# First full version of a two-layer pre-norm GNN kernel: gathers, one-hot segment sums over 128-node windows, and hand-written semaphores on five engines

A Trainium2 kernel in raw Bass, reviewed for correctness before it was run.

## The reference

~~~python
import numpy as np
import jax
import jax.numpy as jnp
def _softmax(x, axis=-1):
    return jax.nn.softmax(x, axis=axis)
def _gelu(x):
    return jax.nn.gelu(x, approximate=True)
def _silu(x):
    return jax.nn.silu(x)
def _sigmoid(x):
    return jax.nn.sigmoid(x)
def _layernorm(x, axis=-1, eps=1e-05):
    m = jnp.mean(x, axis=axis, keepdims=True)
    v = jnp.var(x, axis=axis, keepdims=True)
    return (x - m) / jnp.sqrt(v + eps)
def _scatter_add(tgt, idx, src, axis=0):
    return tgt.at[idx].add(src)
def _segment_sum(src, seg, n):
    return jax.ops.segment_sum(src, seg, n)
kernel_name = 'mk_gnn_preln_d2_gnn_r8_87165e'
def setup_inputs(seed: int=0):
    np.random.seed(seed)
    _w = jnp.asarray
    def _rec_inputs():
        import jax
        import jax.numpy as jnp
        _gk = jax.random.key(seed)
        x = -0.0001006 + 1 * jax.random.normal(jax.random.fold_in(_gk, 1), (6250, 96), jnp.float32)
        src = jax.random.randint(jax.random.fold_in(_gk, 2), (200000,), 0, 6250, jnp.int32)
        dst = jnp.minimum((6250 * jax.random.uniform(jax.random.fold_in(_gk, 3), (200000,)) ** 2.0).astype(jnp.int32), 49999)
        _o = jnp.argsort(dst, stable=True)
        src = src[_o]
        dst = dst[_o]
        edge_attr_96 = 5.93493e-05 + 1.00006 * jax.random.normal(jax.random.fold_in(_gk, 12), (200000, 96), jnp.float32)
        return (x, src, dst, edge_attr_96)
    x, src, dst, edge_attr_96 = _rec_inputs()
    def _L0_gnn_setup():
        import jax, jax.numpy as jnp
        import numpy as np
        N_NODES = 6250
        N_EDGES = 100000
        NIN = 96
        NOUT = 96
        key = jax.random.key(seed)
        ks = jax.random.split(key, 10)
        s = 1.0 / np.sqrt(NIN)
        so = 1.0 / np.sqrt(NOUT)
        return {'x': jax.random.normal(ks[0], (N_NODES, NIN), dtype=jnp.float32), 'edge_index': jax.random.randint(ks[1], (2, N_EDGES), 0, N_NODES, dtype=jnp.int64), 'edge_attr': jax.random.normal(ks[2], (N_EDGES, NIN), dtype=jnp.float32), 'W_edge': jax.random.uniform(ks[3], (NIN, NIN), jnp.float32, -s, s), 'b_edge': jax.random.uniform(ks[4], (NIN,), jnp.float32, -s, s), 'eps': jnp.zeros((), dtype=jnp.float32), 'W1': jax.random.uniform(ks[5], (NOUT, NIN), jnp.float32, -s, s), 'b1': jax.random.uniform(ks[6], (NOUT,), jnp.float32, -s, s), 'W2': jax.random.uniform(ks[7], (NOUT, NOUT), jnp.float32, -so, so), 'b2': jax.random.uniform(ks[8], (NOUT,), jnp.float32, -so, so)}
    _L0_gnn_all = _L0_gnn_setup()
    _L0_gnn_in = {k: v for k, v in _L0_gnn_all.items() if k in ('W_edge', 'b_edge', 'eps', 'W1', 'b1', 'W2', 'b2')}
    del _L0_gnn_all
    def _L1_gnn_setup():
        import jax, jax.numpy as jnp
        import numpy as np
        EPS = 1e-07
        BETA = 1.0
        key = jax.random.key(seed)
        k1, k2, k3, k4 = jax.random.split(key, 4)
        N, E, D_IN, D_OUT = (6250, 100000, 96, 96)
        feat = jax.random.normal(k1, (N, D_IN), dtype=jnp.float32)
        src = jax.random.randint(k2, (E,), 0, N, dtype=jnp.int32)
        dst = jax.random.randint(k3, (E,), 0, N, dtype=jnp.int32)
        W = jax.random.normal(k4, (D_IN, D_OUT), dtype=jnp.float32) / np.sqrt(D_IN)
        b = jnp.zeros((D_OUT,), dtype=jnp.float32)
        return {'feat': feat, 'src': src, 'dst': dst, 'W': W, 'b': b}
    _L1_gnn_all = _L1_gnn_setup()
    _L1_gnn_in = {k: v for k, v in _L1_gnn_all.items() if k in ('W', 'b')}
    del _L1_gnn_all
    return {'x': x, 'src': src, 'dst': dst, 'edge_attr_96': edge_attr_96, 'L0_gnn_W_edge': _L0_gnn_in['W_edge'], 'L0_gnn_b_edge': _L0_gnn_in['b_edge'], 'L0_gnn_eps': _L0_gnn_in['eps'], 'L0_gnn_W1': _L0_gnn_in['W1'], 'L0_gnn_b1': _L0_gnn_in['b1'], 'L0_gnn_W2': _L0_gnn_in['W2'], 'L0_gnn_b2': _L0_gnn_in['b2'], 'L1_gnn_W': _L1_gnn_in['W'], 'L1_gnn_b': _L1_gnn_in['b']}
def reference(x, src, dst, edge_attr_96, L0_gnn_W_edge, L0_gnn_b_edge, L0_gnn_eps, L0_gnn_W1, L0_gnn_b1, L0_gnn_W2, L0_gnn_b2, L1_gnn_W, L1_gnn_b):
    import jax
    import jax.numpy as jnp
    def _L0_gnn_ref(x, edge_index, edge_attr, W_edge, b_edge, eps, W1, b1, W2, b2):
        import jax, jax.numpy as jnp
        import numpy as np
        N_NODES = 6250
        N_EDGES = 100000
        NIN = 96
        NOUT = 96
        ea = edge_attr @ W_edge.T + b_edge
        src, dst = (edge_index[0], edge_index[1])
        msg = jax.nn.relu(x[src] + ea)
        aggr = jax.ops.segment_sum(msg, dst, num_segments=N_NODES)
        h = (1.0 + eps) * x + aggr
        h = jax.nn.relu(h @ W1.T + b1)
        return h @ W2.T + b2
    def _L1_gnn_ref(feat, src, dst, W, b):
        import jax, jax.numpy as jnp
        import numpy as np
        EPS = 1e-07
        BETA = 1.0
        N = feat.shape[0]
        m = jax.nn.relu(feat[src]) + EPS
        logits = BETA * m
        seg_max = jax.ops.segment_max(logits, dst, num_segments=N)
        ex = jnp.exp(logits - seg_max[dst])
        denom = jax.ops.segment_sum(ex, dst, num_segments=N)
        a = ex / denom[dst]
        msg = jax.ops.segment_sum(a * m, dst, num_segments=N)
        feats = feat + msg
        return feats @ W + b
    edge_index = jnp.stack([src, dst])
    h = jnp.maximum(_layernorm(x, axis=-1), 0.0)
    x = x + _L0_gnn_ref(h, edge_index, edge_attr_96, L0_gnn_W_edge, L0_gnn_b_edge, L0_gnn_eps, L0_gnn_W1, L0_gnn_b1, L0_gnn_W2, L0_gnn_b2)
    h = jnp.maximum(_layernorm(x, axis=-1), 0.0)
    x = x + _L1_gnn_ref(h, src, dst, L1_gnn_W, L1_gnn_b)
    return x
_drawn_inputs = setup_inputs
def setup_inputs(seed=0):
    import zlib
    import numpy as np
    out = dict(_drawn_inputs(seed))
    spreads = {'L1_gnn_b': (0.0, 0.434)}
    factors = {'L0_gnn_b1': 8.0, 'L0_gnn_b2': 4.791}
    for name, (base, spread) in spreads.items():
        noise = np.random.default_rng([zlib.crc32(name.encode()), seed]).standard_normal(out[name].shape)
        drawn = base * np.exp(spread * noise) if base else spread * noise
        out[name] = jnp.asarray(drawn.astype(out[name].dtype))
    for name, factor in factors.items():
        out[name] = (out[name] * factor).astype(out[name].dtype)
    return out
~~~

## The kernel

A first version; none has passed the check yet.

The kernel runs both graph layers in one launch. Node features stay in SBUF, a per-node table goes to DRAM, and each chunk of 1024 dst-sorted edges gathers its source rows by indirect DMA. A one-hot matmul turns each chunk into sums over a 128-node window, which VectorE adds into a transposed accumulator at a run-time offset, with a conditional loop for chunks that span more windows. Layer 1 stores `m*exp(m)` and `exp(m)` per node, so softmax aggregation becomes two segment sums and one division.

~~~python
from contextlib import ExitStack
import numpy as np
import concourse.bass as bass
from concourse import mybir
F32 = mybir.dt.float32
I32 = mybir.dt.int32
ALU = mybir.AluOpType
ACT = mybir.ActivationFunctionType
AX = mybir.AxisListType
P = 128
N = 6250
E = 200000
D = 96
NP = 125
NJ = N // NP
LN_EPS = 1e-5
MSG_EPS = 1e-7
T = 8
CE = T * P
NS = 4
NC = -(-E // (CE * NS)) * NS
HC = NC // 2
WIN = 128
WIN_LOG2 = 7
NW = N + 1 + WIN
MAXWIN = N // WIN + 2
JG = 5
NG = NJ // JG
UC = 250
TH = T // 2
def gnn_kernel(nc, x, src, dst, edge_t, w_edge_t, b_edge, eps, w1_t, b1, w2_t, b2, wg, bg, out):
    table0 = nc.dram_tensor("table0", (N, D), F32, kind="Internal").ap()
    table1 = nc.dram_tensor("table1", (N, 2 * D), F32, kind="Internal").ap()
    with ExitStack() as ctx:
        def sb(name, shape, dt=F32):
            return ctx.enter_context(nc.sbuf_tensor(name, shape, dt))
        def sem(name):
            return ctx.enter_context(nc.semaphore(name))
        xs = sb("xs", [NP, NJ, D])
        hs = sb("hs", [NP, NJ, D])
        acc = sb("acc", [D, 2, NW])
        h1t = sb("h1t", [D, N])
        rows = sb("rows", [P, NS, T, 2 * D])
        edges = sb("edges", [D, NS, CE])
        index = sb("index", [P, NS, T], I32)
        onehot = sb("onehot", [P, 2, T, WIN])
        onehot_x = sb("onehot_x", [P, T, WIN])
        dstf = sb("dstf", [P, NC * T])
        first_bc = sb("first_bc", [P, NC])
        first_x = sb("first_x", [P, 1])
        win_step = sb("win_step", [P, MAXWIN])
        iota_w = sb("iota_w", [P, WIN])
        ident = sb("ident", [P, P])
        upper = sb("upper", [P, P])
        ones = sb("ones", [P, P])
        iota_i = sb("iota_i", [P, P], I32)
        iota_d = sb("iota_d", [P, P], I32)
        step_i = sb("step_i", [P, MAXWIN], I32)
        span = sb("span", [P, 2, NC])
        ends = sb("ends", [HC, 2, 2])
        dspan = sb("dspan", [HC, 2])
        ispan = sb("ispan", [HC, 2], I32)
        more_i = sb("more_i", [HC, 2], I32)
        more = sb("more", [HC, 2])
        diag = sb("diag", [HC, 2, HC])
        meta = sb("meta", [1, NC, 3], I32)
        wet = sb("wet", [D, D])
        w1s = sb("w1s", [D, D])
        w2s = sb("w2s", [D, D])
        wgs = sb("wgs", [D, D])
        b1c = sb("b1c", [D, 1])
        epsc = sb("epsc", [D, 1])
        epsp = sb("epsp", [D, 1])
        bec = sb("bec", [NP, D])
        b2c = sb("b2c", [NP, D])
        bgc = sb("bgc", [NP, D])
        stat = sb("stat", [NP, 4, NJ])
        dsti = onehot[:, :, :, :].rearrange("p a b c -> p (a b c)").bitcast(I32)[:, 0:NC * T]
        rows_flat = rows[:, :, :, :].rearrange("p a b c -> p (a b c)")
        sq = rows_flat[0:NP, 0:NJ * D].rearrange("p (j d) -> p j d", d=D)
        HJ = NJ // 2
        stage = rows_flat[0:NP, 0:HJ * 2 * D].rearrange("p (j d) -> p j d", d=2 * D)
        uT = acc[:, 1, 0:N]
        ps = ctx.enter_context(nc.psum_tensor("ps", [P, 8, 512], F32))
        ea_ps = [ps[:, 2 * k:2 * k + 2, 0:TH * D] for k in range(2)]
        sum_ps = [ps[0:D, 4 + k, 0:2 * WIN] for k in range(2)]
        sumx_ps = ps[0:D, 6, 0:2 * WIN]
        x_in = sem("x_in")
        w_in = sem("w_in")
        dst_in = sem("dst_in")
        iota_ready = sem("iota_ready")
        const_ready = sem("const_ready")
        centered = sem("centered")
        squared = sem("squared")
        variance = sem("variance")
        deviation = sem("deviation")
        scaled = sem("scaled")
        features = sem("features")
        table_ready = sem("table_ready")
        table_out = sem("table_out")
        logit_ready = sem("logit_ready")
        exp_ready = sem("exp_ready")
        stage_ready = sem("stage_ready")
        stage_out = sem("stage_out")
        span_ready = sem("span_ready")
        span_turned = sem("span_turned")
        windows_ready = sem("windows_ready")
        meta_ps = sem("meta_ps")
        meta_ready = sem("meta_ready")
        epsp_ready = sem("epsp_ready")
        turned = sem("turned")
        turned_out = sem("turned_out")
        hidden_ps = sem("hidden_ps")
        hidden_out = sem("hidden_out")
        node_ps = sem("node_ps")
        node_out = sem("node_out")
        zeroed = sem("zeroed")
        update_ready = sem("update_ready")
        out_done = sem("out_done")
        vchain = sem("vchain")
        edges_in = [sem(f"edges_in{u}") for u in range(NS)]
        index_in = [sem(f"index_in{u}") for u in range(NS)]
        rows_in = [sem(f"rows_in{u}") for u in range(NS)]
        ea_done = sem("ea_done")
        add_done = sem("add_done")
        msg_done = sem("msg_done")
        onehot_done = sem("onehot_done")
        sum_done = sem("sum_done")
        acc_done = sem("acc_done")
        layer_summed = sem("layer_summed")
        x_first = [sem(f"x_first{l}") for l in range(2)]
        x_onehot = [sem(f"x_onehot{l}") for l in range(2)]
        x_sum = [sem(f"x_sum{l}") for l in range(2)]
        x_acc = [sem(f"x_acc{l}") for l in range(2)]
        def meta_of(engine, c, what, most):
            cell = meta[0:1, bass.ds(c, 1), what:what + 1].rearrange("a b c -> a (b c)")
            return engine.value_load(cell, min_val=0, max_val=most)
        def by_column(buf):
            return buf.rearrange("f (p j) -> f j p", j=NJ)
        t1 = table1.rearrange("(p j) d -> p j d", j=NJ)
        block = ctx.enter_context(nc.Block())
        @block.sync
        def _(sp):
            sp.dma_start(xs[:, :, :], x.rearrange("(p j) d -> p j d", j=NJ)).then_inc(x_in, 16)
            for buf, b in ((bec, b_edge), (b2c, b2), (bgc, bg)):
                sp.dma_start(buf[:, :], b.to_broadcast([NP, D])).then_inc(w_in, 16)
            for buf, w in ((wet, w_edge_t), (w1s, w1_t), (w2s, w2_t), (wgs, wg), (b1c, b1)):
                sp.dma_start(buf[:, :], w).then_inc(w_in, 16)
            sp.dma_start(epsc[:, :], eps.to_broadcast([D, 1])).then_inc(w_in, 16)
            sp.dma_start(dsti, dst).then_inc(dst_in, 16)
            sp.wait_ge(table_ready, 1)
            sp.dma_start(table0.rearrange("(p j) d -> p j d", j=NJ), sq).then_inc(table_out, 16)
            for layer in range(2):
                with sp.Fori(0, NC // NS) as i:
                    for u in range(NS):
                        c = i * NS + u
                        sp.wait_ge(rows_in[u], (i + layer * (NC // NS)) * (16 * T))
                        sp.dma_start(index[:, u, :], src[bass.ds(c, 1), :, :].rearrange("a p t -> (a p) t")
                                     ).then_inc(index_in[u], 16)
                        if layer == 0:
                            sp.wait_ge(ea_done, c + 1)
                            sp.dma_start(edges[:, u, :], edge_t[:, bass.ds(c * CE, CE)]
                                         ).then_inc(edges_in[u], 16)
                if layer == 0:
                    for half in range(2):
                        sp.wait_ge(stage_ready, half + 1)
                        sp.dma_start(t1[:, half * HJ:(half + 1) * HJ, :], stage).then_inc(stage_out, 16)
            sp.wait_ge(node_out, 2 * NG)
            sp.dma_start(out.rearrange("(p j) d -> p j d", j=NJ), xs[:, :, :]).then_inc(out_done, 16)
            sp.wait_ge(out_done, 16)
        @block.gpsimd
        def _(pool):
            nc.gpsimd.iota(iota_d[:, :], pattern=[[1, P]], base=0, channel_multiplier=-1).then_inc(iota_ready, 1)
            nc.gpsimd.iota(iota_i[:, :], pattern=[[1, P]], base=0, channel_multiplier=0).then_inc(iota_ready, 1)
            nc.gpsimd.iota(step_i[:, :], pattern=[[WIN, MAXWIN]], base=WIN,
                           channel_multiplier=0).then_inc(iota_ready, 1)
            for layer in range(2):
                if layer == 0:
                    pool.wait_ge(table_out, 16)
                else:
                    pool.wait_ge(stage_out, 32)
                width = (layer + 1) * D
                table = (table0, table1)[layer]
                with pool.Fori(0, NC // NS) as i:
                    for u in range(NS):
                        pool.wait_ge(sum_done, i * NS + (u + layer * NC + 2))
                        pool.wait_ge(index_in[u], (i + 1 + layer * (NC // NS)) * 16)
                        for t in range(T):
                            nc.gpsimd.indirect_dma_start(
                                out=rows[:, u, t, 0:width], out_offset=None, in_=table,
                                in_offset=bass.IndirectOffsetOnAxis(ap=index[:, u, t:t + 1], axis=0),
                            ).then_inc(rows_in[u], 16)
        @block.tensor
        def _(pe):
            pe.sem_inc(ea_done, NS)
            pe.sem_inc(sum_done, NS)
            def transposes(layer):
                pe.wait_ge(features, layer + 1)
                for g in range(NG):
                    if g >= 2:
                        pe.wait_ge(turned_out, layer * NG + g - 1)
                    for k in range(JG):
                        last = nc.tensor.transpose(
                            ps[0:D, 2 * (g % 2) + k // 4, (k % 4) * P:(k % 4) * P + NP],
                            hs[:, g * JG + k, :], ident[0:NP, 0:NP])
                    last.then_inc(turned, 1)
            def sums(layer, u, into, hot):
                for part in range(layer + 1):
                    lo = D if layer == 0 else part * D
                    for t in range(T):
                        last = nc.tensor.matmul(into[:, part * WIN:(part + 1) * WIN], rows[:, u, t, lo:lo + D],
                                                hot[:, t, :], start=(t == 0), stop=(t == T - 1))
                return last
            def edge_loop(layer):
                with pe.Fori(0, NC // NS) as i:
                    for u in range(NS):
                        c = i * NS + u
                        if layer == 0:
                            pe.wait_ge(edges_in[u], (i + 1) * 16)
                            pe.wait_ge(msg_done, c + 1)
                            for t in range(T):
                                last = nc.tensor.matmul(ea_ps[u % 2][:, t // TH, (t % TH) * D:(t % TH + 1) * D],
                                                        edges[:, u, t * P:(t + 1) * P], wet[:, :],
                                                        start=True, stop=True)
                            last.then_inc(ea_done, 1)
                            pe.wait_ge(msg_done, c + 3)
                        else:
                            pe.wait_ge(rows_in[u], (i + 1 + NC // NS) * (16 * T))
                        pe.wait_ge(onehot_done, c + (1 + layer * NC))
                        pe.wait_ge(acc_done, c + (1 + layer * NC))
                        sums(layer, u, sum_ps[u % 2], onehot[:, u % 2]).then_inc(sum_done, 1)
                        n = meta_of(pe, c, 1, MAXWIN)
                        with pe.If(n > 0):
                            before = meta_of(pe, c, 2, NC * MAXWIN)
                            with pe.Fori(0, n) as k:
                                pe.wait_ge(x_onehot[layer], before + k + 1)
                                sums(layer, u, sumx_ps, onehot_x[:, :, :]).then_inc(x_sum[layer], 1)
            def node_layer(ready, n_ready, inputs, weight, layer):
                pe.wait_ge(ready, n_ready)
                for g in range(NG):
                    if g >= 4:
                        pe.wait_ge(node_out, layer * NG + g - 3)
                    for k in range(JG):
                        last = nc.tensor.matmul(ps[0:NP, g % 4, k * D:(k + 1) * D],
                                                by_column(inputs)[:, g * JG + k, :], weight[:, :],
                                                start=True, stop=True)
                    last.then_inc(node_ps, 1)
            pe.wait_ge(const_ready, 1)
            transposes(0)
            pe.wait_ge(span_ready, 1)
            for q in range(2):
                for half in range(2):
                    last = nc.tensor.transpose(ps[0:HC, 6, (2 * q + half) * P:(2 * q + half + 1) * P],
                                               span[:, q, half * HC:(half + 1) * HC], ident[:, :])
            last.then_inc(span_turned, 1)
            pe.wait_ge(windows_ready, 1)
            for half in range(2):
                nc.tensor.matmul(ps[0:1, 7, half * HC:(half + 1) * HC], ends[:, 0, half:half + 1],
                                 ident[0:HC, 0:HC], start=True, stop=True)
                nc.tensor.matmul(ps[0:1, 7, NC + half * HC:NC + (half + 1) * HC], more[:, half:half + 1],
                                 ident[0:HC, 0:HC], start=True, stop=True)
            nc.tensor.matmul(ps[0:1, 5, 0:HC], more[:, 0:1], upper[0:HC, 0:HC], start=True, stop=True)
            nc.tensor.matmul(ps[0:1, 5, HC:NC], more[:, 0:1], ones[0:HC, 0:HC], start=True, stop=False)
            nc.tensor.matmul(ps[0:1, 5, HC:NC], more[:, 1:2], upper[0:HC, 0:HC], start=False, stop=True)
            nc.tensor.matmul(ps[:, 4, 0:NC], ones[0:HC, :], diag[:, :, :].rearrange("p a b -> p (a b)"),
                             start=True, stop=True).then_inc(meta_ps, 1)
            pe.wait_ge(w_in, 16 * 9)
            pe.wait_ge(meta_ready, 1)
            pe.wait_ge(turned_out, NG)
            edge_loop(0)
            pe.wait_ge(layer_summed, 1)
            with pe.Fori(0, N // UC // JG) as i:
                for k in range(JG):
                    pe.wait_ge(hidden_out, i * JG + k + 1)
                    nc.tensor.matmul(ps[0:D, k, 0:UC], w1s[:, :], acc[:, 0, bass.ds((i * JG + k) * UC, UC)],
                                     start=True, stop=True).then_inc(hidden_ps, 1)
            node_layer(hidden_out, JG + N // UC, uT, w2s, 0)
            pe.wait_ge(node_out, NG)
            transposes(1)
            edge_loop(1)
            node_layer(update_ready, 1, acc[:, 0, 0:N], wgs, 1)
        @block.scalar
        def _(act):
            act.sem_inc(msg_done, 2)
            act.sem_inc(hidden_out, JG)
            act.wait_ge(w_in, 16 * 9)
            nc.scalar.activation(epsp[:, :], epsc[:, :], ACT.Copy, bias=1.0).then_inc(epsp_ready, 1)
            def norm(layer):
                act.wait_ge(centered, layer + 1)
                nc.scalar.activation(sq, hs[:, :, :], ACT.Square).then_inc(squared, 1)
                act.wait_ge(variance, layer + 1)
                nc.scalar.activation(stat[:, 2, :], stat[:, 1, :], ACT.Sqrt).then_inc(deviation, 1)
                act.wait_ge(scaled, layer + 1)
                nc.scalar.activation(hs[:, :, :], hs[:, :, :], ACT.Relu).then_inc(features, 1)
            def turned_to(dest, scale, layer):
                for g in range(NG):
                    act.wait_ge(turned, layer * NG + g + 1)
                    for b, j0, n in ((0, 0, 4), (1, 4, 1)):
                        last = nc.scalar.activation(
                            by_column(dest)[:, g * JG + j0:g * JG + j0 + n, :],
                            ps[0:D, 2 * (g % 2) + b, 0:n * P].rearrange("f (j p) -> f j p", p=P)[:, :, 0:NP],
                            ACT.Copy, scale=scale)
                    last.then_inc(turned_out, 1)
            norm(0)
            act.wait_ge(epsp_ready, 1)
            turned_to(acc[:, 0, 0:N], epsp[:, 0:1], 0)
            with act.Fori(0, NC // NS) as i:
                for u in range(NS):
                    act.wait_ge(add_done, i * NS + (u + 1))
                    nc.scalar.activation(rows[:, u, :, D:2 * D].rearrange("p (a b) d -> p a b d", b=TH),
                                         ea_ps[u % 2].rearrange("p a (b d) -> p a b d", d=D),
                                         ACT.Relu).then_inc(msg_done, 1)
            with act.Fori(0, N // UC // JG) as i:
                for k in range(JG):
                    act.wait_ge(hidden_ps, i * JG + k + 1)
                    nc.scalar.activation(uT[:, bass.ds((i * JG + k) * UC, UC)], ps[0:D, k, 0:UC],
                                         ACT.Relu, bias=b1c[:, 0:1]).then_inc(hidden_out, 1)
            norm(1)
            for half in range(2):
                act.wait_ge(logit_ready, half + 1)
                nc.scalar.activation(stage[:, :, D:2 * D], stage[:, :, 0:D], ACT.Exp).then_inc(exp_ready, 1)
            turned_to(h1t[:, :], 1.0, 1)
        @block.vector
        def _(dve):
            steps = [0]
            def chain(ins):
                steps[0] += 1
                ins.then_inc(vchain, 1)
                dve.wait_ge(vchain, steps[0])
            def per_node(k):
                return stat[:, k, :].rearrange("p (j a) -> p j a", a=1).to_broadcast([NP, NJ, D])
            def per_feature(b):
                return b[:, :].rearrange("p (a d) -> p a d", a=1).to_broadcast([NP, NJ, D])
            def norm(layer):
                chain(nc.vector.tensor_reduce(stat[:, 0, :], xs[:, :, :], AX.X, ALU.add))
                chain(nc.vector.tensor_scalar(stat[:, 0, :], stat[:, 0, :], 1.0 / D, None, ALU.mult))
                nc.vector.tensor_tensor(hs[:, :, :], xs[:, :, :], per_node(0), ALU.subtract).then_inc(centered, 1)
                dve.wait_ge(squared, layer + 1)
                chain(nc.vector.tensor_reduce(stat[:, 1, :], sq, AX.X, ALU.add))
                nc.vector.tensor_scalar(stat[:, 1, :], stat[:, 1, :], 1.0 / D, LN_EPS, ALU.mult,
                                        ALU.add).then_inc(variance, 1)
                dve.wait_ge(deviation, layer + 1)
                chain(nc.vector.reciprocal(stat[:, 3, :], stat[:, 2, :]))
                nc.vector.tensor_tensor(hs[:, :, :], hs[:, :, :], per_node(3), ALU.mult).then_inc(scaled, 1)
                dve.wait_ge(features, layer + 1)
            def edge_loop(layer):
                def onehots(into, c, first):
                    for t in range(T):
                        last = nc.vector.tensor_scalar(into[:, t, :], iota_w[:, :], first,
                                                       dstf[:, bass.ds(c * T + t, 1)], ALU.add, ALU.is_equal)
                    return last
                def add_window(sums_of, first):
                    window = acc[:, 0:layer + 1, bass.ds(first, WIN)]
                    return nc.vector.tensor_tensor(
                        window, window, sums_of[:, 0:(layer + 1) * WIN].rearrange("f (a w) -> f a w", w=WIN), ALU.add)
                with dve.Fori(0, NC // NS) as i:
                    for u in range(NS):
                        c = i * NS + u
                        dve.wait_ge(sum_done, c + (3 + layer * NC))
                        onehots(onehot[:, u % 2], c, first_bc[:, bass.ds(c, 1)]).then_inc(onehot_done, 1)
                        if layer == 0:
                            dve.wait_ge(ea_done, c + (1 + NS))
                            dve.wait_ge(rows_in[u], (i + 1) * (16 * T))
                            lin = ea_ps[u % 2].rearrange("p a (b d) -> p a b d", d=D)
                            nc.vector.tensor_tensor(lin, lin, rows[:, u, :, 0:D].rearrange(
                                "p (a b) d -> p a b d", b=TH), ALU.add).then_inc(add_done, 1)
                        first = meta_of(dve, c, 0, N)
                        dve.wait_ge(sum_done, c + (1 + NS + layer * NC))
                        dve.wait_ge(acc_done, c + (2 + layer * NC))
                        add_window(sum_ps[u % 2], first).then_inc(acc_done, 1)
                        n = meta_of(dve, c, 1, MAXWIN)
                        with dve.If(n > 0):
                            before = meta_of(dve, c, 2, NC * MAXWIN)
                            with dve.Fori(0, n) as k:
                                nc.vector.tensor_tensor(first_x[:, :], first_bc[:, bass.ds(c, 1)],
                                                        win_step[:, bass.ds(k, 1)],
                                                        ALU.add).then_inc(x_first[layer], 1)
                                dve.wait_ge(x_first[layer], before + k + 1)
                                onehots(onehot_x, c, first_x[:, 0:1]).then_inc(x_onehot[layer], 1)
                                dve.wait_ge(x_sum[layer], before + k + 1)
                                at = nc.s_assert_within(first + (k + 1) * WIN, 0, N)
                                add_window(sumx_ps, at).then_inc(x_acc[layer], 1)
                                dve.wait_ge(x_acc[layer], before + k + 1)
                dve.wait_ge(acc_done, 2 + (layer + 1) * NC)
                dve.sem_inc(layer_summed, 1)
            def add_layer(layer):
                for g in range(NG):
                    dve.wait_ge(node_ps, layer * NG + g + 1)
                    part = xs[:, g * JG:(g + 1) * JG, :].rearrange("p j d -> p (j d)")
                    nc.vector.tensor_tensor(part, part, ps[0:NP, g % 4, 0:JG * D], ALU.add).then_inc(node_out, 1)
            dve.sem_inc(acc_done, 2)
            dve.wait_ge(x_in, 16)
            norm(0)
            dve.wait_ge(w_in, 16 * 9)
            nc.vector.tensor_tensor(sq, hs[:, :, :], per_feature(bec), ALU.add).then_inc(table_ready, 1)
            nc.vector.memset(ones[:, :], 1.0)
            nc.vector.memset(acc[:, 0, N:NW], 0.0)
            dve.wait_ge(iota_ready, 3)
            nc.vector.tensor_scalar(ident[:, :], iota_d[:, :], 0.0, None, ALU.is_equal)
            nc.vector.tensor_scalar(upper[:, :], iota_d[:, :], 0.0, None, ALU.is_gt)
            nc.vector.tensor_copy(iota_w[:, :], iota_i[:, 0:WIN])
            nc.vector.tensor_copy(win_step[:, :], step_i[:, :]).then_inc(const_ready, 1)
            dve.wait_ge(const_ready, 1)
            dve.wait_ge(dst_in, 16)
            chain(nc.vector.tensor_copy(dstf[:, :], dsti))
            by_chunk = dstf[:, :].rearrange("p (c t) -> p c t", t=T)
            nc.vector.tensor_reduce(span[:, 0, :], by_chunk, AX.X, ALU.min)
            nc.vector.tensor_reduce(span[:, 1, :], by_chunk, AX.X, ALU.max).then_inc(span_ready, 1)
            dve.wait_ge(span_turned, 1)
            turned_span = ps[0:HC, 6, :].rearrange("c (q h p) -> c q h p", q=2, h=2)
            nc.vector.tensor_reduce(ends[:, 0, :], turned_span[:, 0], AX.X, ALU.min)
            chain(nc.vector.tensor_reduce(ends[:, 1, :], turned_span[:, 1], AX.X, ALU.max))
            chain(nc.vector.tensor_tensor(dspan[:, :], ends[:, 1, :], ends[:, 0, :], ALU.subtract))
            chain(nc.vector.tensor_copy(ispan[:, :], dspan[:, :]))
            chain(nc.vector.tensor_scalar(more_i[:, :], ispan[:, :], WIN_LOG2, None, ALU.logical_shift_right))
            nc.vector.tensor_copy(more[:, :], more_i[:, :])
            for half in range(2):
                last = nc.vector.tensor_scalar(diag[:, half, :], ident[0:HC, 0:HC], ends[:, 0, half:half + 1], None,
                                               ALU.mult)
            last.then_inc(windows_ready, 1)
            dve.wait_ge(meta_ps, 1)
            for what, bank, lo in ((0, 7, 0), (1, 7, NC), (2, 5, 0)):
                nc.vector.tensor_copy(meta[:, :, what], ps[0:1, bank, lo:lo + NC])
            nc.vector.tensor_copy(first_bc[:, :], ps[:, 4, 0:NC]).then_inc(meta_ready, 1)
            chain(nc.vector.tensor_tensor(xs[:, :, :], xs[:, :, :], per_feature(b2c), ALU.add))
            dve.wait_ge(meta_ready, 1)
            dve.wait_ge(turned_out, NG)
            edge_loop(0)
            add_layer(0)
            dve.wait_ge(node_out, NG)
            norm(1)
            for half in range(2):
                if half:
                    dve.wait_ge(stage_out, 16)
                nc.vector.tensor_scalar(stage[:, :, 0:D], hs[:, half * HJ:(half + 1) * HJ, :], MSG_EPS, None,
                                        ALU.add).then_inc(logit_ready, 1)
                dve.wait_ge(exp_ready, half + 1)
                nc.vector.tensor_tensor(stage[:, :, 0:D], stage[:, :, 0:D], stage[:, :, D:2 * D],
                                        ALU.mult).then_inc(stage_ready, 1)
            chain(nc.vector.tensor_tensor(xs[:, :, :], xs[:, :, :], per_feature(bgc), ALU.add))
            chain(nc.vector.memset(acc[:, :, :], 0.0))
            edge_loop(1)
            total, weight = acc[:, 0, 0:N], acc[:, 1, 0:N]
            chain(nc.vector.tensor_scalar(weight, weight, 0.5, None, ALU.max))
            chain(nc.vector.reciprocal(weight, weight))
            chain(nc.vector.tensor_tensor(total, total, weight, ALU.mult))
            dve.wait_ge(turned_out, 2 * NG)
            nc.vector.tensor_tensor(total, total, h1t[:, :], ALU.add).then_inc(update_ready, 1)
            add_layer(1)
_ORDER = ("x", "src", "dst", "edge_t", "w_edge_t", "b_edge", "eps", "w1_t", "b1", "w2_t", "b2", "wg", "bg")
def kernel(x, src, dst, edge_attr_96, L0_gnn_W_edge, L0_gnn_b_edge, L0_gnn_eps, L0_gnn_W1, L0_gnn_b1,
           L0_gnn_W2, L0_gnn_b2, L1_gnn_W, L1_gnn_b):
    import concourse.bacc as bacc
    from concourse.bass_utils import run_bass_kernel_spmd
    def tiles(a, pad):
        full = np.full((NC * CE,), pad, np.int32)
        full[:E] = np.asarray(a)
        return full.reshape(NC, T, P)
    edge_t = np.zeros((D, NC * CE), np.float32)
    edge_t[:, :E] = np.asarray(edge_attr_96).T
    arrays = {
        "x": np.asarray(x),
        "src": np.ascontiguousarray(tiles(src, 0).transpose(0, 2, 1)),
        "dst": np.ascontiguousarray(tiles(dst, N).transpose(2, 0, 1).reshape(P, NC * T)),
        "edge_t": edge_t,
        "w_edge_t": np.ascontiguousarray(np.asarray(L0_gnn_W_edge).T),
        "b_edge": np.asarray(L0_gnn_b_edge).reshape(1, D),
        "eps": np.asarray(L0_gnn_eps).reshape(1, 1),
        "w1_t": np.ascontiguousarray(np.asarray(L0_gnn_W1).T),
        "b1": np.asarray(L0_gnn_b1).reshape(D, 1),
        "w2_t": np.ascontiguousarray(np.asarray(L0_gnn_W2).T),
        "b2": np.asarray(L0_gnn_b2).reshape(1, D),
        "wg": np.asarray(L1_gnn_W),
        "bg": np.asarray(L1_gnn_b).reshape(1, D),
    }
    nc = bacc.Bacc("TRN2", target_bir_lowering=False, num_devices=1)
    args = [nc.dram_tensor(k, arrays[k].shape, mybir.dt.from_np(arrays[k].dtype), kind="ExternalInput").ap()
            for k in _ORDER]
    out = nc.dram_tensor("out", (N, D), F32, kind="ExternalOutput").ap()
    gnn_kernel(nc, *args, out)
    r = run_bass_kernel_spmd(nc, [arrays], core_ids=[0])
    return r.results[0]["out"]
~~~

## The check

The check is the build for the chip, then a run in the instruction-level simulator with its race detector on. The run must end, and the outputs must be finite and agree with the reference within bounds. The ways it can end:

A. it passes
B. a data race: two accesses to the same memory (SBUF, PSUM or DRAM) that nothing orders, a PSUM bank conflict among them
C. a semaphore race: a wait that different increments can meet, or an increment or clear that is not ordered with a wait and can change what the wait sees
D. deadlock or hang: instructions wait on each other for ever, whether the build finds the cycle, the simulator stops, or the run times out
E. NaN or inf turns up in an output or on the way
F. wrong values: finite, but they differ from the reference by more than the check allows
G. a read of memory that was never written or still holds another tile's data, or an access out of bounds
H. the build refuses the kernel: no space, an operand or instruction that the hardware rules do not allow, or a check of the builder such as low-precision accumulation
I. the chip stops the program with an error

## The review, before the run

**Sizes.** NC=196, HC=98, NG=10, MAXWIN=50, NW=6379. The SBUF tensors sum to about 186.6 kB per partition; the Trainium skill's SBUF page leaves about 208 KiB usable. `ps` takes all eight banks. `dsti` needs 1568 of the 2048 words in `onehot`. `sq` and `stage` need 4800 of the 6144 words in `rows`.

**Ring of four (`rows`, `index`, `edges`).**
- Gather c waits `sum_done >= c+2`. `sum_done` starts at 4, so sums 0..c-3 are complete. That covers chunk c-4 and also its extra-window sums, which PE issues before sum c-3.
- `edges` reuse waits `ea_done >= c+1`, so chunk c-4 is done.
- `index` reuse waits for all eight gathers of the previous trip, 128 counts. No later gather can add to `rows_in[u]` early, because each needs the new index first.
- ScalarE's write to `rows[:, u, :, D:2*D]` follows `add_done`, then `rows_in`, then pool's `sum_done` wait. Safe.

**PSUM.**
- `ea_ps` parity: PE waits `msg_done >= c+1` (starts at 2), so message c-2 is read.
- `sum_ps` parity: `acc_done >= c+1` (starts at 2), so add c-2 is done.
- Setup banks 4, 5 and 7 are released by `meta_ready`, and banks 0–3 by `turned_out`.
- Hidden tiles use banks 0–4 after `layer_summed`; reuse waits `hidden_out >= m+1` with a start of 5.
- Node tiles wait `node_out`. Before layer 1's node tiles, `update_ready` follows `turned_out >= 20`.
- Part 1's `start=True` in layer 1 clears only written-bits, and part 0 is already complete, so its data stands.

**One-hot and accumulator.** `onehot` reuse waits `sum_done >= c+3`, so sum c-2 is done. Successive in-place adds to `acc` wait `acc_done >= c+2`, so add c-1 is done. At the layer boundary `acc_done` is 198 and `sum_done` 200, matching the layer-1 offsets.

**Totals.** `w_in` gets 144 = 16*9. `msg_done` ends at 198 and its last wait is 198. `hidden_out` ends at 30 = JG+25. `node_out` ends at 20. `sum_done` ends at 396, and the last VectorE wait is 396. No wait exceeds its supply.

**Deadlock.** Chunk c runs ea, add, message, sum, acc, each on an earlier product. SP, pool and PE look back only. ScalarE's second exp waits on `stage_out` through VectorE, and nothing SP needs there waits on PE's layer-1 work.

**Overlays and same-engine hazards.** `sq` to gather goes through `table_out`; `stage` to gather goes through `stage_out >= 32`. The second half of `stage` waits `stage_out >= 16`. VectorE's dependent steps use `chain` or a wait on their own semaphore, or a wait on another engine that had waited for them, such as `exp_ready`. ScalarE waits `epsp_ready` before using `epsp`. The layer-1 memset of `acc` comes after all `node_ps`, so PE has finished reading `uT`.

**Indices.** `src` as (c,p,t), `dst` as (p,c,t) and edge columns t*128+p agree. Padding goes to column 6250; its window ends at 6377 and is zeroed. The lowest edge density is about 16 per node, so a chunk spans about 64 nodes and `more` is zero. The last chunk spans only about 20 nodes, so the extra-window branch builds but should not run.

**Numerics.** Layernormed features keep `exp` moderate without subtracting a maximum. Any non-empty node has denominator at least 1, so `max(0.5)` touches only empty nodes, whose total is 0, as in the reference. Biases enter once each. The matmul orientations for `wet`, `w1s`, `w2s` and `wgs` are right.

**Least trusted.** The run-time addressing and control flow: pointer scalars such as `dstf[:, bass.ds(c * T + t, 1)]`, `value_load` on PE, and `Fori(0, n)` inside `If`, with `win_step[:, bass.ds(k, 1)]` relying on k being bounded by 49. The integer shift immediate and `ACT.Copy` with a bias or a pointer scale come next. These are builder questions that the ordering analysis cannot close.

A 52%, B 9%, C 5%, D 5%, E 2%, F 5%, G 3%, H 17%, I 2%.
Forecast: A.

## The result

The version passed the check.

## Why

The run ended, the race detector raised nothing and the values agreed. No earlier try or run with a part left out is shown, so the reasons below come from the code and from counting. Every "would have" is not run.

**Accumulator.** Consecutive chunks span about 64 nodes or fewer, while each add covers 128 columns, so successive `add_window` calls overlap in `acc`. `dve.wait_ge(acc_done, c + (2 + layer * NC))` handles this. The count starts at 2, so add c begins only after adds 0 to c-1 have finished. With `1` in place of `2`, this wait alone would no longer cover add c-1.

**Sums in PSUM.** PE waits `acc_done >= c + 1 + layer*NC`, so add c-2 has read the bank that `sum_ps[u % 2]` reuses. VectorE waits `sum_done >= c + 1 + NS + layer*NC` before reading, which means sum c itself is complete. Counts run on across layers: after layer 0 `sum_done` is 200 and `acc_done` is 198. Without the `layer * NC` term, every layer-1 wait on these two inside the edge loops would already be met.

**Gather ring.** Eight gathers share `rows_in[u]`, and every wait on it asks for whole trips, `(16 * T)` each. SP reloads `index[:, u]` only after all eight have finished, and the next gathers need that reload, so no later gather can fill an earlier count. A wait for 16 more instead of 128 could pass while other gathers were in flight. Reuse of `rows[:, u]` is held by `sum_done >= c + 2 + layer*NC`, which means sum c-4 is complete.

**Accumulation groups.** The Trainium skill's PSUM page says a starting matmul clears the written-bits of its whole bank on the quadrants it writes.
- In bank 5 the `0:HC` matmul is issued before the pair that accumulates into `HC:NC`. By that page, issued between the two, it would have cleared the pair's bits, and the second matmul would have overwritten instead of added.
- In layer 1 the two parts share a bank, but `sums` finishes part 0 before part 1 starts.

**Bank hand-over between phases.** The hidden matmuls take banks 0 to 4 after `layer_summed`. That increment follows `dve.wait_ge(acc_done, 2 + (layer + 1) * NC)`, so it stands for completed adds. Layer 1's node tiles follow `update_ready`, which follows `turned_out >= 2 * NG`.

**Overlays.** `sq` and `stage` lie in `rows`. Layer-0 gathers wait `table_out >= 16` and layer-1 gathers wait `stage_out >= 32`. The second half of `stage` waits `stage_out >= 16`.

**Tail columns.** The last chunk holds 200000 - 195*1024 = 320 real edges and 704 padded ones at column 6250. Its window reaches past column 6250, and `nc.vector.memset(acc[:, 0, N:NW], 0.0)` has written those columns. Without it, layer 0 would have read SBUF that was never written.

**Numerics.** A layernormed value over 96 features cannot exceed about 9.75, so `exp` stays near 17,000 at most without a segment maximum. Any node with an edge has a denominator of at least 1, so `max(0.5)` alters only empty nodes, whose total is 0.

**Not settled.** The lowest density is about 16 edges per node, so `more` should be zero for every chunk. The bodies under `If(n > 0)`, with `onehot_x`, `first_x` and the `x_*` semaphores, were built, but their run-time behaviour is not run.

## On a chip

No chip run is shown. The Trainium skill's ScalarE page gives `exp` and `sqrt` table errors measured on silicon. By the code, several VectorE results, such as `ident` and the zeroed tail of `acc`, carry no increment of their own and are published by later instructions' increments (`const_ready` is the first), and only the simulator's ordering has been tested there.

## The review in hindsight

The forecast was right. What decided it was counting each semaphore from its starting value through both layers, for example `sum_done` ending at 396 against a last VectorE wait of 396, together with following each ring slot and bank to its previous user.

It kept 17% for a refusal by the builder, over run-time pointer scalars, nested control flow, the shift immediate and `ACT.Copy` with a bias or scale. The pass settles that all of these build. It also noted that the extra-window branch should not run, which limits what the pass proves.

One line leaves a premise unstated: "VectorE's dependent steps use `chain` or a wait on their own semaphore." The tail memset of `acc`, `ident` and `iota_w` carry no increment of their own. They rest on `const_ready`, attached to the later `tensor_copy` into `win_step`, and so on VectorE finishing in order. The check accepted this, but the review did not argue it.

## What to carry to other kernels

In a kernel with hand-written semaphores, write down each semaphore's starting value and its total after every phase, and turn each wait into "chunk c-k is finished" before judging buffer reuse. Where several DMAs that can be in flight together share a semaphore, wait only for the total of all of them, and let none of the next batch start before that. In PSUM, check that no other starting matmul falls into the same bank between the members of an accumulation group. When a branch depends on data, work out whether the inputs take it before counting it as tested.
